# A change to a kernel

A Trainium2 kernel in raw Bass. Each change is traced through the code before it is run; then its result is given, and at the end why.

## The inputs

From the reference program:

~~~python
kernel_name = 'mk_flamingo_gated_d1_seqx_r2_c77b94'
~~~

The reference program's inputs, by name, type and shape:

~~~text
x: float32 [2, 2048, 512]
ctx_1024: float32 [2, 77, 512]
g_xattn: float32 [1]
g_ffn: float32 [1]
L0_xattn_Wq: float32 [512, 512]
L0_xattn_Wk: float32 [512, 512]
L0_xattn_Wv: float32 [512, 512]
L0_xattn_Wo: float32 [512, 512]
L0_ffn_w_gate: int32 [1536, 512]
L0_ffn_w_up: int32 [1536, 512]
L0_ffn_w_down: int32 [512, 1536]
~~~

## The kernel

This version passes the check below. Parts that the changes do not touch are left out, as marked.

~~~python
import concourse.bass as bass
from concourse import mybir
from contextlib import ExitStack
def flamingo_gated_block(
    nc: bass.Bass,
    x: bass.AP,
    ctx_t: bass.AP,
    g_xattn: bass.AP,
    g_ffn: bass.AP,
    wq_t: bass.AP,
    wk_t: bass.AP,
    wv_t: bass.AP,
    wo_t: bass.AP,
    w_gate_t: bass.AP,
    w_up_t: bass.AP,
    w_down_t: bass.AP,
    x_mid: bass.AP,
    out: bass.AP,
):
    f32, f32r, i32 = mybir.dt.float32, mybir.dt.float32r, mybir.dt.int32
    ALU = mybir.AluOpType
    ACT = mybir.ActivationFunctionType
    AX = mybir.AxisListType
    P = 128
    B, SQ, D = x.shape
    SK = ctx_t.shape[1] // B
    HID = w_gate_t.shape[1]
    H, HD = 16, 32
    SCALE = HD ** -0.5
    NEG = -1e9
    EPS = 1e-5
    W_SCALE = 1.0 / 127.0
    KD = D // P
    TT = 4
    TB = TT * P
    NB = B * SQ // TB
    BPB = SQ // TB
    HG = P // HD
    G = H // HG
    GK = HG * SK
    UH = H // 2
    CH = -(-GK // 3)
    CS = [0, CH, GK - CH]
    NC = 3 * G
    MH = HID // P
    x_f = x.rearrange("b s d -> (b s) d").rearrange("(n t p) d -> n p t d", p=P, t=TT)
    out_f = out.rearrange("b s d -> (b s) d").rearrange("(n t p) d -> n p t d", p=P, t=TT)
    mid_f = x_mid.rearrange("(n t p) d -> n p t d", p=P, t=TT)
    def t_base(n):
        return 4 + 16 * n
    V_AT = 4 + 4
    M_Q1 = V_AT + B
    def m_base(n):
        return M_Q1 + 4 + 12 * (n - 1) - (4 if isinstance(n, int) and n == NB else 0)
    def h_base(n):
        return 8 + 8 * (n - 1)
    T_P2 = t_base(NB - 1) + 12
    M_LAST = m_base(NB)
    M_P2 = M_LAST + 8
    H_LAST = h_base(NB - 1) + 4
    ctx = ExitStack()
    with ctx:
        def sb(name, shape, dt=f32, where=ctx):
            return where.enter_context(nc.sbuf_tensor(name, shape, dt))
        def sem(name):
            return ctx.enter_context(nc.semaphore(name))
# ... lines 67 to 82 left out
            wq = sb("wq", [P, 2, KD, D], f32r, a1)
# ... lines 84 to 87 left out
        with ExitStack() as b1:
            qT = sb("qT", [P, 2, G, TB], f32r, b1)
            K = sb("K", [P, 2, B, G, GK], f32r, b1)
# ... lines 91 to 97 left out
            wq_stage = sb("wq_stage", [P, KD, D], f32, c0)
            wk_stage = sb("wk_stage", [P, KD, D], f32, c0)
            ctx_stage = sb("ctx_stage", [P, KD, B * SK], f32, c0)
# ... lines 101 to 103 left out
        with ExitStack() as d1:
            V = sb("V", [P, 2, B, NC, P], f32r, d1)
# ... lines 106 to 108 left out
            v_full = sb("v_full", [P, B, NC, P], f32, e0)
# ... lines 110 to 113 left out
        wo = sb("wo", [P, 2, KD, D], f32r)
        x_res = sb("x_res", [P, TT, D])
        psum = ctx.enter_context(nc.psum_tensor("psum", [P, 8, 512], f32))
        s_bank = [psum[:, 0:2, :], psum[:, 2:4, :]]
        t_bank = [psum[:, 4, :], psum[:, 5, :]]
        m_bank = [psum[:, 6, :], psum[:, 7, :]]
# ... lines 120 to 125 left out
        wk_in, wv_in, wo_in = sem("wk_in"), sem("wv_in"), sem("wo_in")
        wq_in = [sem(f"wq_in{k}") for k in range(KD)]
        ctx_in = sem("ctx_in")
        w_hi = sem("w_hi")
        w_split = sem("w_split")
        k_zero, v_zero = sem("k_zero"), sem("v_zero")
        k_hi = sem("k_hi")
        v_in = [sem(f"v_in{b}") for b in range(B)]
        v_hi, v_split = sem("v_hi"), sem("v_split")
        x_in = [sem(f"x_in{t}") for t in range(TT)]
# ... lines 136 to 141 left out
        t_full, t_hi, t_free = sem("t_full"), sem("t_hi"), sem("t_free")
        m_full, m_hi, m_free = sem("m_full"), sem("m_hi"), sem("m_free")
# ... lines 144 to 175 left out
        PARTS = raw_parts()
# ... lines 177 to 185 left out
        V_PLACES = v_places()
        def raw_copy(i):
            srcs, dst = PARTS[i]
            src = raw[:, i % 3]
            if len(srcs) == 1:
                src = src.rearrange("p k c -> p (k c)").rearrange("p (m d) -> p m d", d=D)
            return dst, src
        def raw_arrived(i):
            return 16 * sum(len(PARTS[j][0]) for j in range(i % 3, i + 1, 3))
        block = ctx.enter_context(nc.Block())
        @block.sync
        def _(sp):
            def load_x(n, first=False):
                if not first:
                    sp.wait_ge(t_full, t_base(n - 2) + 4)
                for t in range(TT):
                    sp.dma_start(x_ln[:, t, :], x_f[n, :, t, :]).then_inc(x_in[t], 16)
            def residual(n, first=False, ahead=False, between={}):
                for t in range(TT):
                    if not first:
                        sp.wait_ge(mid_out[t], 16 * (n - 1))
                    sp.dma_start(x_res[:, t, :], x_f[n - 1, :, t, :]).then_inc(res_in[t], 16)
                if ahead:
                    load_x(n + 2)
                for i in between.get(-1, []):
                    fetch(i)
                for t in range(TT):
                    sp.wait_ge(m_free, m_base(n) + 5 + t)
                    sp.dma_start(mid_f[n - 1, :, t, :], x_res[:, t, :]).then_inc(mid_out[t], 16)
                    for i in between.get(t, []):
                        fetch(i)
            load_x(0, first=True)
            sp.dma_start(ctx_stage[:, :, :], ctx_t.rearrange("(k p) n -> p k n", p=P)).then_inc(ctx_in, 16)
            sp.dma_start(wk_stage[:, :, :], wk_t.rearrange("(k p) n -> p k n", p=P)).then_inc(wk_in, 16)
            for k in range(KD):
                sp.dma_start(wq_stage[:, k, :], wq_t[k * P:(k + 1) * P, :]).then_inc(wq_in[k], 16)
            sp.wait_ge(t_full, 4)
            load_x(1, first=True)
            sp.dma_start(wv_stage[:, :, :], wv_t.rearrange("(k p) n -> p k n", p=P)).then_inc(wv_in, 16)
            sp.dma_start(x_res[:, :, :], wo_t.rearrange("(k p) n -> p k n", p=P)).then_inc(wo_in, 16)
            sp.wait_ge(v_zero, 1)
            for b in range(B):
                sp.wait_ge(m_free, V_AT + b + 1)
                to = v_full[:, b].rearrange("p (m c) n -> p m c n", c=3)
                of = v_keys[:, b].rearrange("p (m n) -> p m n", m=G)
                for c, j, row, key, rows in V_PLACES:
                    sp.dma_start(to[row:row + rows, :, c, j * HD:(j + 1) * HD],
                                 of[key:key + rows, :, j * HD:(j + 1) * HD]).then_inc(v_in[b], 16)
            load_x(2)
            sp.wait_ge(w_split, KD + 2)
            residual(1, first=True, ahead=True)
            with sp.Fori(2, NB - 2) as n:
                residual(n, ahead=True)
            residual(NB - 2)
            def fetch(i):
                if i >= 3:
                    sp.wait_ge(raw_used[i % 3], i // 3)
                srcs, _ = PARTS[i]
                for src, cols in srcs:
                    if cols is None:
                        dst = raw[:, i % 3].rearrange("p k c -> p (k c)").rearrange("p (m d) -> p m d", d=D)
                    else:
                        dst = raw[:, i % 3, :, cols]
                    sp.dma_start(dst, src).then_inc(raw_in[i % 3], 16)
            def load_mid(n, slot):
                sp.dma_start(x2[:, slot], mid_f[n]).then_inc(x2_in[slot], 16)
            for i in range(3):
                fetch(i)
            residual(NB - 1, between={-1: [3], 1: [4, 5], 3: [6, 7, 8]})
            sp.wait_ge(s1_full, 4 * NB)
            load_mid(0, 0)
            residual(NB, between={-1: [9, 10, 11, 12], 1: [13], 3: [14]})
# ... lines 258 to 260 left out
            def store(n, slot):
                for t in range(TT):
                    sp.wait_ge(m_free, M_P2 + 4 * n + t + 1)
                    sp.dma_start(out_f[n, :, t, :], x2[:, slot, t, :]).then_inc(out_done[slot], 16)
# ... lines 265 to 274 left out
        def _(pool):
            steps = [0]
            def step(ins):
                steps[0] += 1
                ins.then_inc(const_step, 1)
                pool.wait_ge(const_step, steps[0])
            def select(t, pattern, base, channel, fill, op):
                step(nc.gpsimd.affine_select(out=t, in_=t, compare_op=op, fill=fill, base=base,
                                             pattern=pattern, channel_multiplier=channel))
# ... lines 284 to 287 left out
            def normalise(n):
                pool.wait_ge(stats_ready, 4 * n + 4)
                pool.sem_inc(pool_passed, 1)
                nc.gpsimd.tensor_scalar(rstd[:, :], mv[:, :, 1], 1.0, EPS, ALU.mult, ALU.add).then_inc(var_eps, 1)
                nc.gpsimd.tensor_scalar(nmean[:, :], mv[:, :, 0], -1.0, 0.0, ALU.mult, ALU.add).then_inc(var_eps, 1)
                pool.wait_ge(var_eps, 2 * n + 2)
                nc.gpsimd.tensor_tensor(rstd[:, :], rstd[:, :], half[:, :], ALU.pow).then_inc(rstd_ready, 1)
                pool.wait_ge(rstd_ready, n + 1)
                pool.sem_inc(pool_passed, 1)
                for t in range(TT):
                    nc.gpsimd.tensor_scalar(x_ln[:, t, :], x_ln[:, t, :], nmean[:, t:t + 1], rstd[:, t:t + 1],
                                            ALU.add, ALU.mult).then_inc(x_normed, 1)
            def probabilities(n, t):
                for u, (rden_ready, p_ready) in enumerate(((rden0_ready, p0_ready), (rden1_ready, p1_ready))):
                    hs = slice(u * UH, (u + 1) * UH)
                    pool.wait_ge(rden_ready, 4 * n + t + 1)
                    nc.gpsimd.tensor_tensor(e[:, t % 2, hs], e[:, t % 2, hs],
                                            rden[:, t % 2, hs].unsqueeze(2).to_broadcast([P, UH, SK]),
                                            ALU.mult).then_inc(p_ready, 1)
            pool.wait_ge(half_ready, 1)
            normalise(0)
            step(nc.gpsimd.memset(causal[:, :, :], 0.0))
            nc.gpsimd.affine_select(out=causal[:, :, :], in_=causal[:, :, :], compare_op=ALU.is_ge, fill=NEG, base=0,
                                    pattern=[[0, HG], [-1, SK]], channel_multiplier=1).then_inc(consts_ready, 1)
            nc.gpsimd.memset(v_full[0:CH], 0.0).then_inc(v_zero, 1)
            normalise(1)
            for t in range(TT):
                probabilities(0, t)
            normalise(2)
            with pool.Fori(1, NB - 2) as n:
                for t in range(TT):
                    probabilities(n, t)
# ... lines 320 to 322 left out
            def rstd2(n):
                pool.wait_ge(stats2_ready, 4 * n + 4)
                pool.sem_inc(pool_passed, 1)
                nc.gpsimd.tensor_scalar(rstd[:, :], mv[:, :, 1], 1.0, EPS, ALU.mult, ALU.add).then_inc(var2_eps, 1)
                pool.wait_ge(var2_eps, n + 1)
                nc.gpsimd.tensor_tensor(rstd[:, :], rstd[:, :], half[:, :], ALU.pow).then_inc(rstd2_ready, 1)
            def convert(i):
                pool.wait_ge(raw_in[i % 3], raw_arrived(i))
                nc.gpsimd.tensor_copy(*raw_copy(i)).then_inc(raw_used[i % 3], 1)
            pool.wait_ge(m_full, m_base(NB - 1))
            for t in range(TT):
                probabilities(NB - 1, t)
# ... lines 335 to 339 left out
            def h_low(n, m):
                pool.wait_ge(h_hi, MH * n + m + 1)
                nc.gpsimd.tensor_tensor(hT[:, 1, m, :], hid[:, m % 2, :], hT[:, 0, m, :].bitcast(f32),
                                        ALU.subtract).then_inc(h_lo, 1)
# ... lines 344 to 355 left out
        def _(act):
            act.dma_start(gates[:, 0:1], g_xattn).then_inc(gates_in, 16)
            act.dma_start(gates[:, 1:2], g_ffn).then_inc(gates_in, 16)
            act.wait_ge(gates_in, 32)
            nc.scalar.activation(gate_t[:, :], gates[:, :], ACT.Tanh).then_inc(gates_tanh, 1)
            def split_hi(arrived, dst, src):
                act.wait_ge(arrived, 16)
                nc.scalar.activation(dst, src, ACT.Copy).then_inc(w_hi, 1)
            def k_high(m):
                act.wait_ge(m_full, m + 1)
                for j in range(HG):
                    rows = slice(j * HD, (j + 1) * HD)
                    last = nc.scalar.activation(K[rows, 0, :, m, j * SK:(j + 1) * SK],
                                                m_bank[m % 2][rows, 0:B * SK].rearrange("p (b s) -> p b s", b=B),
                                                ACT.Copy)
                last.then_inc(k_hi, 1)
            def v_high(b):
                act.wait_ge(v_in[b], 16 * len(V_PLACES))
                nc.scalar.activation(V[0:CH, 0, b], v_full[0:CH, b], ACT.Copy).then_inc(v_hi, 1)
            def wo_high(j):
                split_hi(wo_in, wo[:, 0, 2 * j:2 * j + 2], x_res[:, 2 * j:2 * j + 2, :])
            def t_high(i, slot, dst, src_rows=P):
                act.wait_ge(t_full, i + 1)
                src = t_bank[slot % 2][0:src_rows, :].rearrange("p (c n) -> p c n", c=4)
                nc.scalar.activation(dst, src, ACT.Copy).then_inc(t_hi, 1)
            def x_high(i, t, dst=None):
                t_high(i, t, (xT if dst is None else dst)[:, 0, :, t * P:(t + 1) * P])
            def p_high(n, t, r, at):
                t_high(t_base(n) + at, at, pT[0:CH, 0, 4 * r:4 * r + 4, t * P:(t + 1) * P], CH)
            def m_high(i, slot, dst):
                act.wait_ge(m_full, i + 1)
                nc.scalar.activation(dst, m_bank[slot % 2][:, :], ACT.Copy).then_inc(m_hi, 1)
            def exp0(n, t):
                act.wait_ge(s0_shifted, 4 * n + t + 1)
                nc.scalar.activation(e[:, t % 2, 0:UH, :], e[:, t % 2, 0:UH, :], ACT.Exp, scale=SCALE)\
                    .then_inc(exp0_done, 1)
            def exp1(n, t, between=None):
                act.wait_ge(nmx_ready, 4 * n + t + 1)
                for h in range(UH):
                    last = nc.scalar.activation(
                        e[:, t % 2, UH + h, :], s_bank[1][:, h // HG, (h % HG) * SK:(h % HG + 1) * SK], ACT.Exp,
                        bias=nmx[:, t % 2, h:h + 1], scale=SCALE, accum_out=den[:, t % 2, UH + h:UH + h + 1])
                    if h == UH // 2 - 1 and between is not None:
                        between()
                last.then_inc(exp1_done, 1)
            act.wait_ge(k_zero, 1)
            k_high(0)
            k_high(1)
            x_high(0, 0)
            x_high(1, 1)
            k_high(2)
            k_high(3)
            x_high(2, 2)
            x_high(3, 3)
            for k in range(KD):
                split_hi(wq_in[k], wq[:, 0, k], wq_stage[:, k, :])
            for m in range(G):
                m_high(4 + m, m, qT[:, 0, m, :])
            def convert(i):
                act.wait_ge(raw_in[i % 3], raw_arrived(i))
                nc.scalar.activation(*raw_copy(i), ACT.Copy).then_inc(raw_used[i % 3], 1)
            def step(n, values, query):
                pt_at = 4 if query else 0
                def p(t, r):
                    p_high(n, t, r, pt_at + 3 * t + r)
                    if r == 2 and not query:
                        if t == 0:
                            act.wait_ge(m_full, m_base(NB - 1))
                        convert(2 * t + 1)
                exp0(n, 0)
                if values == "first":
                    exp1(n, 0)
                    for t in range(TT):
                        x_high(t_base(n) + t, t)
                else:
                    def weighted(m):
                        m_high(m_base(n) + m, m, aT[:, 0, m, :])
                        if query:
                            x_high(t_base(n) + m, m)
                    weighted(0)
                    exp1(n, 0, lambda: weighted(1))
                    weighted(2)
                    weighted(3)
                for t in (1, 2):
                    p(t - 1, 0)
                    exp0(n, t)
                    p(t - 1, 1)
                    exp1(n, t)
                    p(t - 1, 2)
                    if values == "first":
                        v_high(t - 1)
                        wo_high(t - 1)
                q_at = (m_base(n) + 8) if values != "first" else M_Q1
                def q(m):
                    if query:
                        m_high(q_at + m, m, qT[:, 0, m, :])
                p(2, 0)
                exp0(n, 3)
                p(2, 1)
                exp1(n, 3, lambda: q(0))
                p(2, 2)
                q(1)
                q(2)
                p(3, 0)
                q(3)
                p(3, 1)
                p(3, 2)
            step(0, "first", True)
            with act.Fori(1, NB - 1) as n:
                step(n, "loop", True)
# ... lines 466 to 473 left out
            x_high(T_P2 + 3, 3, xT2)
            act.wait_ge(m_full, M_LAST + 4)
            def tanh_gate(n, m):
                act.wait_ge(gu_full, MH * n + m + 1)
                nc.scalar.activation(th[:, m % 2, :], psum[:, 2 * (m % 2), :], ACT.Tanh, scale=0.5 * W_SCALE)\
                    .then_inc(tanh_done, 1)
            def h_high(n, m):
                act.wait_ge(gu_free, MH * n + m + 1)
                nc.scalar.activation(hT[:, 0, m, :], hid[:, m % 2, :], ACT.Copy).then_inc(h_hi, 1)
            def ffn(n, more, first=False):
# ... lines 484 to 498 left out
        def _(dve):
            def stats(n, t):
                dve.wait_ge(x_in[t], 16 * n + 16)
                nc.vector.bn_stats(bn[:, t, :], x_ln[:, t, :]).then_inc(bn_done, 1)
                dve.wait_ge(bn_done, 4 * n + t + 1)
                dve.sem_inc(dve_passed, 1)
                nc.vector.bn_aggr(mv[:, t, :], bn[:, t, :]).then_inc(stats_ready, 1)
            def split_lo(i, dst, src, hi):
                dve.wait_ge(w_hi, i)
                nc.vector.tensor_tensor(dst, src, hi.bitcast(f32), ALU.subtract).then_inc(w_split, 1)
            def t_low(i, slot, dst, hi, rows=P):
                dve.wait_ge(t_hi, i + 1)
                src = t_bank[slot % 2][0:rows, :].rearrange("p (c n) -> p c n", c=4)
                nc.vector.tensor_tensor(dst, src, hi.bitcast(f32), ALU.subtract).then_inc(t_free, 1)
            def x_low(i, t, of=None):
                of = xT if of is None else of
                c = slice(t * P, (t + 1) * P)
                t_low(i, t, of[:, 1, :, c], of[:, 0, :, c])
            def p_low(n, t, r, at):
                c = slice(t * P, (t + 1) * P)
                rr = slice(4 * r, 4 * r + 4)
                t_low(t_base(n) + at, at, pT[0:CH, 1, rr, c], pT[0:CH, 0, rr, c], CH)
            def m_low(hi_count, slot, dst, hi):
                dve.wait_ge(m_hi, hi_count)
                nc.vector.tensor_tensor(dst, m_bank[slot % 2][:, :], hi.bitcast(f32), ALU.subtract)\
                    .then_inc(m_free, 1)
            def v_low(n, m):
                m_low(h_base(n) + m + 1, m, aT[:, 1, m, :], aT[:, 0, m, :])
            def q_low(hi_count, m):
                m_low(hi_count, m, qT[:, 1, m, :], qT[:, 0, m, :])
            def unit(u):
                return s_bank[u][:, :, 0:GK].rearrange("p g (h k) -> p g h k", h=HG)
            def shift(n, t):
                dve.wait_ge(s0_full, 4 * n + t + 1)
                nc.vector.reduce_max(mx[:, t % 2, 0:UH], unit(0), AX.X).then_inc(mx0_done, 1)
                dve.wait_ge(mx0_done, 4 * n + t + 1)
                for g in range(2):
                    last = nc.vector.tensor_tensor(
                        e[:, t % 2, g * HG:(g + 1) * HG, :], unit(0)[:, g],
                        mx[:, t % 2, g * HG:(g + 1) * HG].unsqueeze(2).to_broadcast([P, HG, SK]), ALU.subtract)
                last.then_inc(s0_shifted, 1)
                dve.wait_ge(s1_full, 4 * n + t + 1)
                nc.vector.reduce_max(mx[:, t % 2, UH:H], unit(1), AX.X).then_inc(mx1_done, 1)
                dve.wait_ge(mx1_done, 4 * n + t + 1)
                nc.vector.tensor_scalar(nmx[:, t % 2, :], mx[:, t % 2, UH:H], -SCALE, None, ALU.mult)\
                    .then_inc(nmx_ready, 1)
            def slot_free(n, t, query):
                if t >= 2:
                    dve.wait_ge(t_full, t_base(n) + (4 if query else 0) + 3 * (t - 1))
                else:
                    dve.wait_ge(t_full, t_base(n) - 3 + 3 * t)
            def denominator0(n, t):
                dve.wait_ge(exp0_done, 4 * n + t + 1)
                nc.vector.reduce_sum(den[:, t % 2, 0:UH], e[:, t % 2, 0:UH, :], AX.X).then_inc(sum_done, 1)
                dve.wait_ge(sum_done, 4 * n + t + 1)
                nc.vector.reciprocal(rden[:, t % 2, 0:UH], den[:, t % 2, 0:UH]).then_inc(rden0_ready, 1)
            def denominator1(n, t):
                dve.wait_ge(exp1_done, 4 * n + t + 1)
                nc.vector.reciprocal(rden[:, t % 2, UH:H], den[:, t % 2, UH:H]).then_inc(rden1_ready, 1)
            def residual(n, t):
                dve.wait_ge(m_full, m_base(n) + 5 + t)
                dve.wait_ge(res_in[t], 16 * n)
                nc.vector.scalar_tensor_tensor(x_res[:, t, :], m_bank[t % 2][:, :], gate_t[:, 0:1], x_res[:, t, :],
                                               ALU.mult, ALU.add).then_inc(m_free, 1)
            for t in range(TT):
                stats(0, t)
            def k_low(m):
                dve.wait_ge(k_hi, m + 1)
                for j in range(HG):
                    rows = slice(j * HD, (j + 1) * HD)
                    c = slice(j * SK, (j + 1) * SK)
                    last = nc.vector.tensor_tensor(K[rows, 1, :, m, c],
                                                   m_bank[m % 2][rows, 0:B * SK].rearrange("p (b s) -> p b s", b=B),
                                                   K[rows, 0, :, m, c].bitcast(f32), ALU.subtract)
                last.then_inc(m_free, 1)
            def v_low_rows(b):
                dve.wait_ge(v_hi, b + 1)
                nc.vector.tensor_tensor(V[0:CH, 1, b], v_full[0:CH, b], V[0:CH, 0, b].bitcast(f32), ALU.subtract)\
                    .then_inc(v_split, 1)
            def wo_low(j):
                split_lo(KD + j + 1, wo[:, 1, 2 * j:2 * j + 2], x_res[:, 2 * j:2 * j + 2, :],
                         wo[:, 0, 2 * j:2 * j + 2])
            k_low(0)
            k_low(1)
            x_low(0, 0)
            x_low(1, 1)
            k_low(2)
            k_low(3)
            x_low(2, 2)
            x_low(3, 3)
            for k in range(KD):
                split_lo(k + 1, wq[:, 1, k], wq_stage[:, k, :], wq[:, 0, k])
            for m in range(G):
                q_low(m + 1, m)
                stats(1, m)
            dve.wait_ge(gates_tanh, 1)
            nc.vector.tensor_scalar(gate_ffn[:, :], gate_t[:, 1:2], 0.5 * W_SCALE ** 3, None, ALU.mult)\
                .then_inc(gate_ready, 1)
            def step(n, values, query, ahead):
                first = values == "first"
                pt_at = 4 if query else 0
                def p(t, r):
                    p_low(n, t, r, pt_at + 3 * t + r)
                def res(t):
                    if not first:
                        residual(n, t)
                def st(t):
                    if ahead:
                        stats(n + 2, t)
                if not first:
                    slot_free(n, 0, query)
                shift(n, 0)
                if first:
                    for b in range(B):
                        dve.wait_ge(m_full, V_AT + b + 1)
                        nc.vector.tensor_copy(v_keys[0:SK, b], m_bank[b % 2][0:SK, :]).then_inc(m_free, 1)
                    denominator0(n, 0)
                    denominator1(n, 0)
                    for t in range(TT):
                        x_low(t_base(n) + t, t)
                else:
                    for m in range(G):
                        v_low(n, m)
# ... lines 622 to 625 left out
                        if m == 1:
                            denominator1(n, 0)
                    slot_free(n, 1, query)
                shift(n, 1)
                p(0, 0)
                denominator0(n, 1)
                p(0, 1)
                res(0)
                denominator1(n, 1)
                p(0, 2)
                if first:
                    v_low_rows(0)
                    wo_low(0)
                st(0)
                res(1)
                slot_free(n, 2, query)
# ... lines 642 to 644 left out
                p(1, 1)
                res(2)
                denominator1(n, 2)
                p(1, 2)
                if first:
                    v_low_rows(1)
                    wo_low(1)
                st(1)
                res(3)
                slot_free(n, 3, query)
                shift(n, 3)
                q_at = (h_base(n) + 5) if not first else 5
                def q(m):
                    if query:
                        q_low(q_at + m, m)
                p(2, 0)
                denominator0(n, 3)
                p(2, 1)
                st(2)
                q(0)
                denominator1(n, 3)
                p(2, 2)
                st(3)
                q(1)
                q(2)
                p(3, 0)
                q(3)
                p(3, 1)
                p(3, 2)
            step(0, "first", True, True)
            with dve.Fori(1, NB - 2) as n:
                step(n, "loop", True, True)
            step(NB - 2, "loop", True, False)
            step(NB - 1, "loop", False, False)
            def stats2(n, slot, t, arrived):
                if t == 0:
                    dve.wait_ge(x2_in[slot], arrived)
                nc.vector.bn_stats(bn[:, t, :], x2[:, slot, t, :]).then_inc(bn2_done, 1)
                dve.wait_ge(bn2_done, 4 * n + t + 1)
                dve.sem_inc(dve_passed, 1)
                nc.vector.bn_aggr(mv[:, t, :], bn[:, t, :]).then_inc(stats2_ready, 1)
            def normalise2(n, slot):
                dve.wait_ge(rstd2_ready, n + 1)
                for t in range(TT):
                    nc.vector.tensor_scalar(xh[:, t, :], x2[:, slot, t, :], mv[:, t, 0:1], rstd[:, t:t + 1],
                                            ALU.subtract, ALU.mult).then_inc(x2_normed, 1)
            def hidden(n, m):
                dve.wait_ge(tanh_done, MH * n + m + 1)
# ... lines 693 to 743 left out
        def _(pe):
            def product(dst, terms):
                for j, (stat, mov) in enumerate(terms):
                    last = nc.tensor.matmul(dst, stat, mov, start=(j == 0), stop=(j == len(terms) - 1))
                return last
            CROSS = ((0, 0), (1, 0), (0, 1))
            def t_wait(i, always=False):
                if always or not (isinstance(i, int) and i < 2):
                    pe.wait_ge(t_free, i - 1)
            def m_wait(i):
                if not (isinstance(i, int) and i < 2):
                    pe.wait_ge(m_free, i - 1)
            def transpose_x(i, t, normed, ready, src):
                pe.wait_ge(ready, normed)
                t_wait(i)
                for k in range(KD):
                    last = nc.tensor.transpose(t_bank[t % 2][:, k * P:(k + 1) * P], src[:, t, k * P:(k + 1) * P],
                                               ident[:, :])
                last.then_inc(t_full, 1)
            def transpose_p(n, t, r, at):
                if r < 2:
                    pe.wait_ge((p0_ready, p1_ready)[r], 4 * n + t + 1)
                t_wait(t_base(n) + at)
                rows = e[:, t % 2].rearrange("p h k -> p (h k)")
                for j in range(4):
                    g, c = divmod(4 * r + j, 3)
                    last = nc.tensor.transpose(t_bank[at % 2][0:CH, j * P:(j + 1) * P],
                                               rows[:, g * GK + CS[c]:g * GK + CS[c] + CH], ident[:, :])
                last.then_inc(t_full, 1)
            def query(i, m):
                m_wait(i)
                product(m_bank[m % 2][:, :],
                        [(wq[:, a, k, m * P:(m + 1) * P], xT[:, c, k, :]) for k in range(KD) for a, c in CROSS]
                        ).then_inc(m_full, 1)
            def scores(n, t, b, masked, rows=None):
                for u in range(2):
                    if rows is not None:
                        pe.wait_ge(m_free, rows[u])
                    if not (isinstance(n, int) and n == 0 and t == 0):
                        pe.wait_ge((s0_shifted, exp1_done)[u], 4 * n + t)
                    for g in range(2):
                        m = 2 * u + g
                        terms = [(qT[:, a, m, t * P:(t + 1) * P], K[:, c, b, m, :]) for a, c in CROSS]
                        if masked:
                            terms.append((ident[:, :], causal[:, :, :].rearrange("p h k -> p (h k)")))
                        last = product(s_bank[u][:, g, 0:GK], terms)
                    last.then_inc((s0_full, s1_full)[u], 1)
            def values(i, m, b, split):
                pe.wait_ge(t_free, split)
                m_wait(i)
                product(m_bank[m % 2][:, :],
                        [(V[0:CH, a, b, 3 * m + c, :], pT[0:CH, d, 3 * m + c, :]) for c in range(3) for a, d in CROSS]
                        ).then_inc(m_full, 1)
            def project(i, t):
                m_wait(i)
                product(m_bank[t % 2][:, :],
                        [(aT[:, a, m, t * P:(t + 1) * P], wo[:, c, m, :]) for m in range(G) for a, c in CROSS]
                        ).then_inc(m_full, 1)
            pe.wait_ge(const_step, 2)
            def keys(m):
                m_wait(m)
                product(m_bank[m % 2][:, 0:B * SK],
                        [(wk_stage[:, k, m * P:(m + 1) * P], ctx_stage[:, k, :]) for k in range(KD)]
                        ).then_inc(m_full, 1)
            def xt0(t):
                transpose_x(t, t, t + 1, x_normed, x_ln)
            pe.wait_ge(ctx_in, 16)
            pe.wait_ge(wk_in, 16)
            keys(0)
            keys(1)
            xt0(0)
            xt0(1)
            keys(2)
            keys(3)
            xt0(2)
            xt0(3)
            pe.wait_ge(w_split, KD)
            pe.wait_ge(t_free, 4)
            for m in range(G):
                query(4 + m, m)
            pe.wait_ge(consts_ready, 1)
            def step(n, b, b_before, masked, first, more):
                base = None if first else m_base(n)
                q_at = M_Q1 if first else base + 8
                pt_at = 4 if more else 0
                def p(t, r):
                    transpose_p(n, t, r, pt_at + 3 * t + r)
                def xt(t):
                    if more:
                        transpose_x(t_base(n) + t, t, 4 * n + 5 + t, x_normed, x_ln)
                def o(t):
                    if not first:
                        project(base + 4 + t, t)
                def q(m):
                    if more:
                        query(q_at + m, m)
                scores(n, 0, b, masked, (6, 8) if first else (m_base(n) - 2, m_base(n)))
                if first:
                    pe.wait_ge(wv_in, 16)
                    for b_of in range(B):
                        m_wait(V_AT + b_of)
                        product(m_bank[b_of % 2][0:SK, :],
                                [(ctx_stage[:, k, b_of * SK:(b_of + 1) * SK], wv_stage[:, k, :])
                                 for k in range(KD)]).then_inc(m_full, 1)
                        xt(2 * b_of)
                        xt(2 * b_of + 1)
                else:
                    for m in range(G):
                        values(base + m, m, b_before, t_base(n) - 2 + min(m, 2))
                        xt(m)
                scores(n, 1, b, False)
                p(0, 0)
                p(0, 1)
                if not first:
                    pe.wait_ge(m_free, base + 4)
                o(0)
                p(0, 2)
                o(1)
                scores(n, 2, b, False)
                p(1, 0)
                p(1, 1)
                o(2)
                p(1, 2)
                o(3)
                scores(n, 3, b, False)
                p(2, 0)
                p(2, 1)
                if more:
                    pe.wait_ge(t_free, t_base(n) + 4)
                q(0)
                p(2, 2)
                q(1)
                q(2)
                p(3, 0)
                q(3)
                p(3, 1)
                p(3, 2)
            step(0, 0, 0, True, True, True)
            pe.wait_ge(v_split, B)
            pe.wait_ge(w_split, KD + 2)
            for b in range(B):
                if b:
                    step(b * BPB, b, b - 1, True, False, True)
# ... lines 887 to 891 left out
            for t in (0, 1):
                transpose_x(T_P2 + t, t, t + 1, x2_normed, xh)
            pe.wait_ge(m_free, M_LAST + 4)
            for t in range(TT):
                project(M_LAST + 4 + t, t)
                if t < 2:
                    transpose_x(T_P2 + 2 + t, 2 + t, 3 + t, x2_normed, xh)
            def gate_up(n, m, converted=False):
                if m < 2:
                    if not (isinstance(n, int) and n == 0):
                        pe.wait_ge(gu_free, MH * n + m - 1)
                else:
                    pe.wait_ge(gu_free, MH * n + m - 1)
# ... lines 905 to 923 left out
                def xt(t):
                    if more:
                        transpose_x(T_P2 + 4 * n + 4 + t, t, 4 * n + 5 + t, x2_normed, xh)
# ... lines 927 to 940 left out
def kernel(**inputs):
# ... lines 942 to 944 left out
    def t(name):
        return np.ascontiguousarray(np.asarray(inputs[name]).T)
# ... lines 947 to 958 left out
    args = [nc.dram_tensor(n, a.shape, mybir.dt.from_np(a.dtype), kind="ExternalInput").ap() for n, a in arrays.items()]
    args.append(nc.dram_tensor("x_mid", (x.shape[0] * x.shape[1], x.shape[2]), mybir.dt.float32, kind="Internal").ap())
    args.append(nc.dram_tensor("out", x.shape, mybir.dt.float32, kind="ExternalOutput").ap())
# ... lines 962 to 965 left out
~~~

## The check

Each version is built for the chip and then run in the instruction-level simulator with its race detector on. The run must end, and the outputs must be finite and agree with the reference within bounds. A version can fail by a data race, a semaphore race, a deadlock, NaN or inf, wrong values, a read of memory that it has not written, or a refusal by the build. The simulator fills memory that was never written with NaN and refuses most reads of bytes that still belong to an earlier tile. The race detector takes semaphore waits and drains, with what follows from them, as order. Queue order serves between TensorE's matmuls and transposes, except in the row-tile case below; on another engine it does not order a compute instruction's write after an earlier compute instruction's read, whatever the distance. It also counts as data races, when nothing orders them, two engines on one PSUM bank and 32-partition quadrant, reads included; two matmuls from different row tiles of one tiling mode into one bank and quadrant; and two Pool instructions in which different Q7 cores both read or both write the same 16 partitions, the cores being counted from each operand's start partition. A wait on an engine's compute instruction covers its earlier compute instructions. Most reads of SBUF or PSUM bytes last written under another tensor's name are refused, padding included.

## Change 1, to the kernel above

~~~diff
--- before.py
+++ after.py
@@ -46,9 +46,10 @@
     x_f = x.rearrange("b s d -> (b s) d").rearrange("(n t p) d -> n p t d", p=P, t=TT)
     out_f = out.rearrange("b s d -> (b s) d").rearrange("(n t p) d -> n p t d", p=P, t=TT)
     mid_f = x_mid.rearrange("(n t p) d -> n p t d", p=P, t=TT)
+    K_AT = 4
     def t_base(n):
-        return 4 + 16 * n
-    V_AT = 4 + 4
+        return K_AT + G + 16 * n
+    V_AT = 4
     M_Q1 = V_AT + B
     def m_base(n):
         return M_Q1 + 4 + 12 * (n - 1) - (4 if isinstance(n, int) and n == NB else 0)
@@ -127,9 +128,8 @@
         wq_in = [sem(f"wq_in{k}") for k in range(KD)]
         ctx_in = sem("ctx_in")
         w_hi = sem("w_hi")
-        w_split = sem("w_split")
+        w_split, wo_split = sem("w_split"), sem("wo_split")
         k_zero, v_zero = sem("k_zero"), sem("v_zero")
-        k_hi = sem("k_hi")
         v_in = [sem(f"v_in{b}") for b in range(B)]
         v_hi, v_split = sem("v_hi"), sem("v_split")
         x_in = [sem(f"x_in{t}") for t in range(TT)]
@@ -215,10 +215,10 @@
                     for i in between.get(t, []):
                         fetch(i)
             load_x(0, first=True)
+            for k in range(KD):
+                sp.dma_start(wq_stage[:, k, :], wq_t[k * P:(k + 1) * P, :]).then_inc(wq_in[k], 16)
             sp.dma_start(ctx_stage[:, :, :], ctx_t.rearrange("(k p) n -> p k n", p=P)).then_inc(ctx_in, 16)
             sp.dma_start(wk_stage[:, :, :], wk_t.rearrange("(k p) n -> p k n", p=P)).then_inc(wk_in, 16)
-            for k in range(KD):
-                sp.dma_start(wq_stage[:, k, :], wq_t[k * P:(k + 1) * P, :]).then_inc(wq_in[k], 16)
             sp.wait_ge(t_full, 4)
             load_x(1, first=True)
             sp.dma_start(wv_stage[:, :, :], wv_t.rearrange("(k p) n -> p k n", p=P)).then_inc(wv_in, 16)
@@ -232,7 +232,7 @@
                     sp.dma_start(to[row:row + rows, :, c, j * HD:(j + 1) * HD],
                                  of[key:key + rows, :, j * HD:(j + 1) * HD]).then_inc(v_in[b], 16)
             load_x(2)
-            sp.wait_ge(w_split, KD + 2)
+            sp.wait_ge(wo_split, 2)
             residual(1, first=True, ahead=True)
             with sp.Fori(2, NB - 2) as n:
                 residual(n, ahead=True)
@@ -310,9 +310,19 @@
             nc.gpsimd.affine_select(out=causal[:, :, :], in_=causal[:, :, :], compare_op=ALU.is_ge, fill=NEG, base=0,
                                     pattern=[[0, HG], [-1, SK]], channel_multiplier=1).then_inc(consts_ready, 1)
             nc.gpsimd.memset(v_full[0:CH], 0.0).then_inc(v_zero, 1)
+            for j in range(2):
+                pool.wait_ge(w_hi, KD + j + 1)
+                ks = slice(2 * j, 2 * j + 2)
+                nc.gpsimd.tensor_tensor(wo[:, 1, ks], x_res[:, ks, :], wo[:, 0, ks].bitcast(f32),
+                                        ALU.subtract).then_inc(wo_split, 1)
             normalise(1)
             for t in range(TT):
                 probabilities(0, t)
+                if t >= 2:
+                    b = t - 2
+                    pool.wait_ge(v_hi, b + 1)
+                    nc.gpsimd.tensor_tensor(V[0:CH, 1, b], v_full[0:CH, b], V[0:CH, 0, b].bitcast(f32),
+                                            ALU.subtract).then_inc(v_split, 1)
             normalise(2)
             with pool.Fori(1, NB - 2) as n:
                 for t in range(TT):
@@ -362,13 +372,13 @@
                 act.wait_ge(arrived, 16)
                 nc.scalar.activation(dst, src, ACT.Copy).then_inc(w_hi, 1)
             def k_high(m):
-                act.wait_ge(m_full, m + 1)
+                act.wait_ge(t_full, K_AT + m + 1)
                 for j in range(HG):
                     rows = slice(j * HD, (j + 1) * HD)
                     last = nc.scalar.activation(K[rows, 0, :, m, j * SK:(j + 1) * SK],
-                                                m_bank[m % 2][rows, 0:B * SK].rearrange("p (b s) -> p b s", b=B),
+                                                t_bank[m % 2][rows, 0:B * SK].rearrange("p (b s) -> p b s", b=B),
                                                 ACT.Copy)
-                last.then_inc(k_hi, 1)
+                last.then_inc(t_hi, 1)
             def v_high(b):
                 act.wait_ge(v_in[b], 16 * len(V_PLACES))
                 nc.scalar.activation(V[0:CH, 0, b], v_full[0:CH, b], ACT.Copy).then_inc(v_hi, 1)
@@ -398,19 +408,20 @@
                     if h == UH // 2 - 1 and between is not None:
                         between()
                 last.then_inc(exp1_done, 1)
-            act.wait_ge(k_zero, 1)
-            k_high(0)
-            k_high(1)
+            for k in (0, 1):
+                split_hi(wq_in[k], wq[:, 0, k], wq_stage[:, k, :])
             x_high(0, 0)
             x_high(1, 1)
-            k_high(2)
-            k_high(3)
+            for k in (2, 3):
+                split_hi(wq_in[k], wq[:, 0, k], wq_stage[:, k, :])
             x_high(2, 2)
             x_high(3, 3)
-            for k in range(KD):
-                split_hi(wq_in[k], wq[:, 0, k], wq_stage[:, k, :])
+            act.wait_ge(k_zero, 1)
             for m in range(G):
-                m_high(4 + m, m, qT[:, 0, m, :])
+                m_high(m, m, qT[:, 0, m, :])
+                k_high(m)
+                if m < 2:
+                    wo_high(m)
             def convert(i):
                 act.wait_ge(raw_in[i % 3], raw_arrived(i))
                 nc.scalar.activation(*raw_copy(i), ACT.Copy).then_inc(raw_used[i % 3], 1)
@@ -424,9 +435,11 @@
                         convert(2 * t + 1)
                 exp0(n, 0)
                 if values == "first":
+                    x_high(t_base(n), 0)
+                    x_high(t_base(n) + 1, 1)
                     exp1(n, 0)
-                    for t in range(TT):
-                        x_high(t_base(n) + t, t)
+                    x_high(t_base(n) + 2, 2)
+                    x_high(t_base(n) + 3, 3)
                 else:
                     def weighted(m):
                         m_high(m_base(n) + m, m, aT[:, 0, m, :])
@@ -436,30 +449,43 @@
                     exp1(n, 0, lambda: weighted(1))
                     weighted(2)
                     weighted(3)
+                q_at = (m_base(n) + 8) if values != "first" else M_Q1
+                def q(m):
+                    if query:
+                        m_high(q_at + m, m, qT[:, 0, m, :])
                 for t in (1, 2):
                     p(t - 1, 0)
                     exp0(n, t)
                     p(t - 1, 1)
                     exp1(n, t)
                     p(t - 1, 2)
-                    if values == "first":
-                        v_high(t - 1)
-                        wo_high(t - 1)
-                q_at = (m_base(n) + 8) if values != "first" else M_Q1
-                def q(m):
-                    if query:
-                        m_high(q_at + m, m, qT[:, 0, m, :])
-                p(2, 0)
-                exp0(n, 3)
-                p(2, 1)
-                exp1(n, 3, lambda: q(0))
-                p(2, 2)
-                q(1)
-                q(2)
-                p(3, 0)
-                q(3)
-                p(3, 1)
-                p(3, 2)
+                if values == "first":
+                    exp0(n, 3)
+                    q(0)
+                    p(2, 0)
+                    v_high(0)
+                    p(2, 1)
+                    exp1(n, 3)
+                    q(1)
+                    p(2, 2)
+                    v_high(1)
+                    q(2)
+                    p(3, 0)
+                    p(3, 1)
+                    q(3)
+                    p(3, 2)
+                else:
+                    p(2, 0)
+                    exp0(n, 3)
+                    p(2, 1)
+                    exp1(n, 3, lambda: q(0))
+                    p(2, 2)
+                    q(1)
+                    q(2)
+                    p(3, 0)
+                    q(3)
+                    p(3, 1)
+                    p(3, 2)
             step(0, "first", True)
             with act.Fori(1, NB - 1) as n:
                 step(n, "loop", True)
@@ -563,33 +589,25 @@
             for t in range(TT):
                 stats(0, t)
             def k_low(m):
-                dve.wait_ge(k_hi, m + 1)
+                dve.wait_ge(t_hi, K_AT + m + 1)
                 for j in range(HG):
                     rows = slice(j * HD, (j + 1) * HD)
                     c = slice(j * SK, (j + 1) * SK)
                     last = nc.vector.tensor_tensor(K[rows, 1, :, m, c],
-                                                   m_bank[m % 2][rows, 0:B * SK].rearrange("p (b s) -> p b s", b=B),
+                                                   t_bank[m % 2][rows, 0:B * SK].rearrange("p (b s) -> p b s", b=B),
                                                    K[rows, 0, :, m, c].bitcast(f32), ALU.subtract)
-                last.then_inc(m_free, 1)
-            def v_low_rows(b):
-                dve.wait_ge(v_hi, b + 1)
-                nc.vector.tensor_tensor(V[0:CH, 1, b], v_full[0:CH, b], V[0:CH, 0, b].bitcast(f32), ALU.subtract)\
-                    .then_inc(v_split, 1)
-            def wo_low(j):
-                split_lo(KD + j + 1, wo[:, 1, 2 * j:2 * j + 2], x_res[:, 2 * j:2 * j + 2, :],
-                         wo[:, 0, 2 * j:2 * j + 2])
-            k_low(0)
-            k_low(1)
+                last.then_inc(t_free, 1)
+            for k in (0, 1):
+                split_lo(k + 1, wq[:, 1, k], wq_stage[:, k, :], wq[:, 0, k])
             x_low(0, 0)
             x_low(1, 1)
-            k_low(2)
-            k_low(3)
+            for k in (2, 3):
+                split_lo(k + 1, wq[:, 1, k], wq_stage[:, k, :], wq[:, 0, k])
             x_low(2, 2)
             x_low(3, 3)
-            for k in range(KD):
-                split_lo(k + 1, wq[:, 1, k], wq_stage[:, k, :], wq[:, 0, k])
             for m in range(G):
                 q_low(m + 1, m)
+                k_low(m)
                 stats(1, m)
             dve.wait_ge(gates_tanh, 1)
             nc.vector.tensor_scalar(gate_ffn[:, :], gate_t[:, 1:2], 0.5 * W_SCALE ** 3, None, ALU.mult)\
@@ -609,13 +627,16 @@
                     slot_free(n, 0, query)
                 shift(n, 0)
                 if first:
-                    for b in range(B):
+                    def v_copy(b):
                         dve.wait_ge(m_full, V_AT + b + 1)
                         nc.vector.tensor_copy(v_keys[0:SK, b], m_bank[b % 2][0:SK, :]).then_inc(m_free, 1)
+                    x_low(t_base(n), 0)
+                    x_low(t_base(n) + 1, 1)
+                    v_copy(0)
                     denominator0(n, 0)
                     denominator1(n, 0)
-                    for t in range(TT):
-                        x_low(t_base(n) + t, t)
+                    x_low(t_base(n) + 2, 2)
+                    x_low(t_base(n) + 3, 3)
                 else:
                     for m in range(G):
                         v_low(n, m)
@@ -626,16 +647,19 @@
                         if m == 1:
                             denominator1(n, 0)
                     slot_free(n, 1, query)
+                q_at = (h_base(n) + 5) if not first else 5
+                def q(m):
+                    if query:
+                        q_low(q_at + m, m)
                 shift(n, 1)
+                if first:
+                    v_copy(1)
                 p(0, 0)
                 denominator0(n, 1)
                 p(0, 1)
                 res(0)
                 denominator1(n, 1)
                 p(0, 2)
-                if first:
-                    v_low_rows(0)
-                    wo_low(0)
                 st(0)
                 res(1)
                 slot_free(n, 2, query)
@@ -646,31 +670,40 @@
                 res(2)
                 denominator1(n, 2)
                 p(1, 2)
-                if first:
-                    v_low_rows(1)
-                    wo_low(1)
                 st(1)
                 res(3)
                 slot_free(n, 3, query)
                 shift(n, 3)
-                q_at = (h_base(n) + 5) if not first else 5
-                def q(m):
-                    if query:
-                        q_low(q_at + m, m)
-                p(2, 0)
-                denominator0(n, 3)
-                p(2, 1)
-                st(2)
-                q(0)
-                denominator1(n, 3)
-                p(2, 2)
-                st(3)
-                q(1)
-                q(2)
-                p(3, 0)
-                q(3)
-                p(3, 1)
-                p(3, 2)
+                if first:
+                    denominator0(n, 3)
+                    q(0)
+                    p(2, 0)
+                    p(2, 1)
+                    st(2)
+                    denominator1(n, 3)
+                    q(1)
+                    p(2, 2)
+                    st(3)
+                    q(2)
+                    p(3, 0)
+                    p(3, 1)
+                    q(3)
+                    p(3, 2)
+                else:
+                    p(2, 0)
+                    denominator0(n, 3)
+                    p(2, 1)
+                    st(2)
+                    q(0)
+                    denominator1(n, 3)
+                    p(2, 2)
+                    st(3)
+                    q(1)
+                    q(2)
+                    p(3, 0)
+                    q(3)
+                    p(3, 1)
+                    p(3, 2)
             step(0, "first", True, True)
             with dve.Fori(1, NB - 2) as n:
                 step(n, "loop", True, True)
@@ -779,6 +812,8 @@
                 for u in range(2):
                     if rows is not None:
                         pe.wait_ge(m_free, rows[u])
+                    if isinstance(n, int) and n == 0 and t == 0:
+                        pe.wait_ge(t_free, K_AT + 2 * u + 2)
                     if not (isinstance(n, int) and n == 0 and t == 0):
                         pe.wait_ge((s0_shifted, exp1_done)[u], 4 * n + t)
                     for g in range(2):
@@ -800,27 +835,19 @@
                         [(aT[:, a, m, t * P:(t + 1) * P], wo[:, c, m, :]) for m in range(G) for a, c in CROSS]
                         ).then_inc(m_full, 1)
             pe.wait_ge(const_step, 2)
-            def keys(m):
-                m_wait(m)
-                product(m_bank[m % 2][:, 0:B * SK],
-                        [(wk_stage[:, k, m * P:(m + 1) * P], ctx_stage[:, k, :]) for k in range(KD)]
-                        ).then_inc(m_full, 1)
-            def xt0(t):
+            for t in range(TT):
                 transpose_x(t, t, t + 1, x_normed, x_ln)
-            pe.wait_ge(ctx_in, 16)
-            pe.wait_ge(wk_in, 16)
-            keys(0)
-            keys(1)
-            xt0(0)
-            xt0(1)
-            keys(2)
-            keys(3)
-            xt0(2)
-            xt0(3)
             pe.wait_ge(w_split, KD)
             pe.wait_ge(t_free, 4)
             for m in range(G):
-                query(4 + m, m)
+                query(m, m)
+                if m == 0:
+                    pe.wait_ge(ctx_in, 16)
+                    pe.wait_ge(wk_in, 16)
+                t_wait(K_AT + m)
+                product(t_bank[m % 2][:, 0:B * SK],
+                        [(wk_stage[:, k, m * P:(m + 1) * P], ctx_stage[:, k, :]) for k in range(KD)]
+                        ).then_inc(t_full, 1)
             pe.wait_ge(consts_ready, 1)
             def step(n, b, b_before, masked, first, more):
                 base = None if first else m_base(n)
@@ -837,20 +864,44 @@
                 def q(m):
                     if more:
                         query(q_at + m, m)
-                scores(n, 0, b, masked, (6, 8) if first else (m_base(n) - 2, m_base(n)))
+                scores(n, 0, b, masked, (2, 4) if first else (m_base(n) - 2, m_base(n)))
                 if first:
                     pe.wait_ge(wv_in, 16)
-                    for b_of in range(B):
+                    def batch_values(b_of):
                         m_wait(V_AT + b_of)
                         product(m_bank[b_of % 2][0:SK, :],
                                 [(ctx_stage[:, k, b_of * SK:(b_of + 1) * SK], wv_stage[:, k, :])
                                  for k in range(KD)]).then_inc(m_full, 1)
-                        xt(2 * b_of)
-                        xt(2 * b_of + 1)
-                else:
-                    for m in range(G):
-                        values(base + m, m, b_before, t_base(n) - 2 + min(m, 2))
-                        xt(m)
+                    xt(0)
+                    xt(1)
+                    batch_values(0)
+                    xt(2)
+                    xt(3)
+                    scores(n, 1, b, False)
+                    batch_values(1)
+                    p(0, 0)
+                    p(0, 1)
+                    p(0, 2)
+                    scores(n, 2, b, False)
+                    p(1, 0)
+                    p(1, 1)
+                    p(1, 2)
+                    scores(n, 3, b, False)
+                    pe.wait_ge(t_free, t_base(n) + 4)
+                    q(0)
+                    p(2, 0)
+                    p(2, 1)
+                    q(1)
+                    p(2, 2)
+                    q(2)
+                    p(3, 0)
+                    p(3, 1)
+                    q(3)
+                    p(3, 2)
+                    return
+                for m in range(G):
+                    values(base + m, m, b_before, t_base(n) - 2 + min(m, 2))
+                    xt(m)
                 scores(n, 1, b, False)
                 p(0, 0)
                 p(0, 1)
@@ -880,7 +931,7 @@
                 p(3, 2)
             step(0, 0, 0, True, True, True)
             pe.wait_ge(v_split, B)
-            pe.wait_ge(w_split, KD + 2)
+            pe.wait_ge(wo_split, 2)
             for b in range(B):
                 if b:
                     step(b * BPB, b, b - 1, True, False, True)
~~~

### Trace

1. Hunks in diff order.
 - Constants: K_AT=4, t_base(n)=8+16n (with G=4), V_AT=4, so M_Q1=6 (the hunks use B=2) and m_base(1)=10.
 - Semaphores: k_hi is dropped and wo_split added.
 - SP: the wq_stage loads move ahead of ctx_stage and wk_stage. The wait before `residual(1)` becomes `wo_split, 2`.
 - Pool: gains the low halves of wo (reads x_res and wo[:,0], writes wo[:,1]) and of V (reads v_full and V[:,0], writes V[:,1]).
 - ACT: k_high reads t_bank and counts on t_full/t_hi. wo_high moves early, v_high late, and step 0 is reordered.
 - DVE: k_low reads t_bank and increments t_free. v_low_rows and wo_low go, v_copy is split, and step 0 is reordered.
 - PE: keys go into t_bank (banks 4, 5), between the queries. Step 0 is reordered, and scores(0,0) gains a t_free wait.

2. t numbering. PE increments t_full for x tiles 0..3 (1..4), keys (5..8), `xt` of step 0 (9..12) and twelve p groups (13..24). t_base(0)=8 and t_base(1)=24 match. ACT's t_hi and DVE's t_free rise in the same order: x 0..3, keys 4..7, x 8..11, p 12..23. Slot parity holds, since both bases are even. T_P2 derives from t_base.

3. m numbering. PE: queries 1..4, batch values 5, 6, then q 7..10; m_base(1)=10. DVE's m_free: q_low 1..4, v_copy 5, 6, q 7..10. m_hi: 4 then 4, so h_base(1)=8 and `q_at = 5` remain right. Step 1's `(m_base(n) - 2, m_base(n))` is (8, 10), which is q1 and q3: the right halves of qT.

4. Can a key overwrite a bank still being read? `t_wait(K_AT + m)` asks t_free >= 3+m. Key 0 (bank 4) follows `pe.wait_ge(t_free, 4)`. Key 1 asks 4 (x tile 3). Key 2 asks 5 (key 0), key 3 asks 6. The first two x tiles of step 0 ask 7 and 8, the last two keys. DVE's t_free follows its own wait on t_hi, so ACT's read is covered too, and ACT's last of four slices covers the earlier three. Banks 4 and 5 are kept apart.

5. Are m_bank reuses covered? Batch value 0 asks m_free>=3 (query 2), value 1 asks 4, q0 asks 5 (v_copy 0), q1 asks 6, q2 asks 7, q3 asks 8. Each names the previous occupant.

6. Is K complete at scores(0,0)? `pe.wait_ge(t_free, K_AT + 2 * u + 2)` gives 6 and 8, keys 0..1 and 0..3. qT is covered by m_free 2 and 4. ACT waits k_zero before k_high, so the memset precedes both halves.

7. Startup deadlock? SP issues x, wq, ctx and wk before it waits t_full 4. Transpose 2 needs t_free 1, hence x_low(0), hence ACT past wq 0 and 1, both already issued. DVE's `split_lo(1..4)` follow w_hi 1..4, and the ACT order agrees. wo_high(0) gets w_hi=5 and wo_high(1) gets 6; they need wo_in, which SP issues after t_full 4 without any dependence on ACT's later work. Pool's waits are 5 and 6, exactly. Pool has already signalled consts_ready and v_zero.

8. Does Pool's wait before normalise(1) close a cycle? w_hi 6 needs queries 0, 1 and keys 0, 1. Those need w_split 4, t_free and the DMAs, plus k_zero, which ACT already needed and whose setting line is left out but sits before normalise(0) or in an unseen spot not altered here. PE reaches xt(0), which waits x_normed 5, only after scores 0, and nothing Pool awaits lies behind that. stats(1,t) needs x_in 32, from load_x(1), issued earlier.

9. Step 0 by hand.
 - PE: scores0, xt0, xt1, value 0, xt2, xt3, scores1, value 1, p00..p02, scores2, p10..p12, scores3, q0, p20, p21, q1, p22, q2, p30, p31, q3, p32.
 - ACT meets x 8, 9 before exp1(0), then x 10, 11, the p and exp chain, exp0(3), q0, p20, v_high(0), p21, exp1(3), q1, p22, v_high(1), q2, p30, p31, q3, p32.
 - DVE has the same q/p order; scores1 needs exp1_done 1, which needs only shift(0,0). p02 asks t_free 13, p_low(0,0,0), after v_copy(1), whose product precedes p00. No cycle.

10. Does Pool's wait on v_hi 1 after probabilities(0,2) block ACT? v_high(0) lies after p20, which needs p0_ready 3, already signalled. Its v_in[0] comes from SP after m_free 5. probabilities(0,3) then needs rden1_ready 4, from exp1(3), behind p21, whose p1_ready 3 was also signalled before the wait. v_hi 2 lies behind p22, which needs no later Pool work. SP's load_x(2) needs m_free 6 and t_full 12, both reached before DVE's st(0). Not a deadlock.

11. Are qT and xT overwritten too soon? q0 is issued after scores3 on PE, and ACT writes qT only after m_full 7; a wait on a PE instruction covers earlier ones. xT lows are awaited by `t_base(n) + 4` = 12. Step 0's x_high waits t_full 9, after all four first queries.

12. The new Pool operands. All are in SBUF and start at partition 0, so no core meets another core's partitions. The printed `h_low` writes the same kind of high/low subtraction on Pool. x_res is rewritten by SP only after wo_split 2, which carries ACT's read through w_hi. PE waits v_split 2 and wo_split 2 before step 1. Neither wo_split nor v_split has a second incrementing engine in the printed lines.

13. Reused SBUF addresses. The ExitStack regions c0 and e0 are shared with tensors whose lines are left out. ctx_stage is now last read at value 1, after scores1. A pT write follows p00's t_full, behind value 1; aT is written only in step 1, behind v_split. e[:,0] was already written before the values in the passing version, while e[:,1] is first written after s0_full 2, now ahead of value 1. Were e[:,1] over ctx_stage, that would be a race; the layout lines are unseen. wo is now written before wv_stage is read, which would matter only if wo lay over wv_stage; the left-out layout lines decide that. No printed line shows either overlap.

14. Banks of s_bank and stats. slot_free(0,2) asks 15 and slot_free(0,3) asks 18, the ends of p(0,*) and p(1,*). mv is rewritten by stats(2,t) only after x_in 48, behind t_full 12 and x_normed 8, so Pool's reads are over.

15. Weighing. No printed line gives a fault: the counts shift together and every bank has its wait. The riskiest new access is keys in t_bank, closed by `t_wait(K_AT + m)`; the remaining doubt is the unseen layout around wo and ctx_stage. The forecast is a pass.

Verdict before the run: it passes the check (chance of passing: 80 in 100).

### Result

The version passed the check.

## Why change 1 passed

A near version failed with a data race:

~~~text
RaceCondition: Single-core race (core 0)
WRITE(qT) without proper synchronization with prior op READ(qT) which is PE instruction #159, but this WRITE is only synchronized with PE instructions through #152.
Prior Instruction I-2771 :  PE Matmult out=[dt.float32@psum_set:[[4096, 128], [1, 308]]] in=[dt.float32r@K_set+2464:[[4928, 128], [1, 308]], dt.float32r@qT_set+256:[[4096, 128], [1, 128]]] start_tensor_calc=False stop_tensor_calc=True tile_size=(128, 128) tile_position=(0, 0) 
[cut]
~~~

From that version to this one (the hunks that bear on the fault; 5 others are left out):

~~~diff
--- before.py
+++ after.py
@@ -459,20 +459,24 @@
                     p(t - 1, 1)
                     exp1(n, t)
-                    if values == "first":
-                        q(t - 1)
                     p(t - 1, 2)
                 if values == "first":
+                    exp0(n, 3)
+                    q(0)
+                    p(2, 0)
                     v_high(0)
-                p(2, 0)
-                exp0(n, 3)
-                p(2, 1)
-                if values == "first":
+                    p(2, 1)
                     exp1(n, 3)
-                    q(2)
+                    q(1)
                     p(2, 2)
                     v_high(1)
+                    q(2)
+                    p(3, 0)
+                    p(3, 1)
                     q(3)
-                    p(3, 0)
+                    p(3, 2)
                 else:
+                    p(2, 0)
+                    exp0(n, 3)
+                    p(2, 1)
                     exp1(n, 3, lambda: q(0))
                     p(2, 2)
@@ -874,20 +882,20 @@
                     p(0, 0)
                     p(0, 1)
-                    pe.wait_ge(t_free, t_base(n) + 4)
-                    q(0)
                     p(0, 2)
                     scores(n, 2, b, False)
                     p(1, 0)
                     p(1, 1)
-                    q(1)
                     p(1, 2)
                     scores(n, 3, b, False)
+                    pe.wait_ge(t_free, t_base(n) + 4)
+                    q(0)
                     p(2, 0)
                     p(2, 1)
+                    q(1)
+                    p(2, 2)
                     q(2)
-                    p(2, 2)
-                    q(3)
                     p(3, 0)
                     p(3, 1)
+                    q(3)
                     p(3, 2)
                     return
~~~

The risky place is the reuse of qT. ACT's `m_high(q_at + m, m, qT[:, 0, m, :])` overwrites all 512 columns of block m, while `scores(n, t, ...)` still reads 128 of them for each t. `s0_full` and `s1_full` count the end of those reads, but ACT meets them, through `s0_shifted` and `nmx_ready`, only for the tiles whose `exp0` and `exp1` stand before the drain. Another order is ACT's wait on `m_full`: q(0) is the seventh product counted there, and by the check's rule a wait on an engine's compute instruction covers its earlier compute instructions. So every score that reads block 0 must be issued on PE before q(0), or lie behind an `exp0` or be covered by another wait that ACT meets before the drain. Here `scores(n, 3, b, False)` stands before `q(0)`, so `m_full` 7 covers all of them; on ACT `exp0(n, 3)` stands before the drain as well.

The near version had `q(0)` after `p(0, 1)`, ahead of `scores(n, 2, b, False)` and `scores(n, 3, b, False)`, and ACT drained it after `exp1(n, 1)` and before `exp0(n, 2)`, so neither order covered scores(0, 2). The message's read is `qT_set+256` with `K_set+2464`. With qT as `[P, 2, G, TB]` that is the high half, m=0, columns from 256: t=2. 2464 is the low half of K, so this is the last CROSS term of scores(0, 2). The writer is not named; it is likely ACT's q(0) drain, synchronized only through #152, likely the last matmul of q(0). The rule comes from the check and the message, the order from the code.

On a chip. No chip run of this version is shown, and a pass in the simulator leaves that open.

The trace in hindsight. The forecast was right. Step 11 decided it: q0 is issued after scores3, and ACT writes qT only after `m_full` 7. Step 9 is false in one word group: exp1_done 1 "needs only shift(0,0)". exp1(0) also stands behind x_high of tiles 8 and 9 on ACT, which need `t_full` 9 and 10; xt(0) and xt(1) precede scores1 on PE, so no cycle follows. Step 13 rested on left-out layout lines; the pass settles that neither e over ctx_stage nor wo over wv_stage gives a fault in the simulator. Step 8 rested on the unseen `k_zero` increment, settled likewise. Step 15 named the keys in t_bank as riskiest; the near run points to qT.

To carry over. When a change moves a product whose drain overwrites an operand of other matmuls, check that every matmul still reading the old operand is issued on PE before the product whose semaphore the draining engine waits for, or is covered by another wait of that engine.
